# A change to a kernel

A Trainium2 kernel in Tile. Each change is traced through the code before it is run; then its result is given, and at the end why.

## The inputs

From the reference program:

~~~python
kernel_name = 'mk_seq_postln_d4_jaxref_r8_ac17f0'
~~~

The reference program's inputs, by name, type and shape:

~~~text
L0_attn_x: float32 [8, 256, 128]
L0_attn_ig_w: float32 [8, 16, 16]
L0_attn_ig_b: float32 [8, 16]
L0_attn_ag_w: float32 [8, 16, 16]
L0_attn_ag_b: float32 [8, 16]
L0_attn_a_param: float32 [128]
L0_ffn_wqkv: float32 [2, 128, 1536]
L0_ffn_q_scale: float32 [2, 64]
L0_ffn_k_scale: float32 [2, 64]
L0_ffn_wo: float32 [2, 512, 128]
L0_ffn_ln_g: float32 [2, 128]
L0_ffn_ln_b: float32 [2, 128]
L0_ffn_w1: float32 [2, 128, 682]
L0_ffn_b1: float32 [2, 682]
L0_ffn_w2: float32 [2, 341, 128]
L0_ffn_b2: float32 [2, 128]
L1_attn_W_in: float32 [128, 512]
L1_attn_conv_w: float32 [256, 1, 4]
L1_attn_conv_b: float32 [256]
L1_attn_W_xproj: float32 [256, 33]
L1_attn_w_dt: float32 [256]
L1_attn_b_dt: float32 [256]
L1_attn_A_log: float32 [256, 16]
L1_attn_D_param: float32 [256]
L1_attn_W_out: float32 [256, 128]
L1_ffn_w_router: float32 [128, 32]
L1_ffn_w_gate: float32 [32, 128, 128]
L1_ffn_w_up: float32 [32, 128, 128]
L1_ffn_w_down: float32 [32, 128, 128]
L2_attn_la_wqs: float32 [16, 128, 64]
L2_attn_la_wks: float32 [16, 128, 64]
L2_attn_la_wvs: float32 [16, 128, 64]
L2_attn_la_pw: float32 [1024, 128]
L2_attn_la_pb: float32 [128]
L2_attn_la_g: float32 [128]
L2_attn_la_b: float32 [128]
L2_attn_lf_w1: float32 [128, 512]
L2_attn_lf_b1: float32 [512]
L2_attn_lf_w2: float32 [512, 128]
L2_attn_lf_b2: float32 [128]
L2_attn_lf_g: float32 [128]
L2_attn_lf_b: float32 [128]
L2_attn_sa_wqs: float32 [16, 128, 64]
L2_attn_sa_wks: float32 [16, 128, 64]
L2_attn_sa_wvs: float32 [16, 128, 64]
L2_attn_sa_pw: float32 [1024, 128]
L2_attn_sa_pb: float32 [128]
L2_attn_sa_g: float32 [128]
L2_attn_sa_b: float32 [128]
L2_attn_pf_w1: float32 [128, 512]
L2_attn_pf_b1: float32 [512]
L2_attn_pf_w2: float32 [512, 128]
L2_attn_pf_b2: float32 [128]
L2_attn_pf_g: float32 [128]
L2_attn_pf_b: float32 [128]
L2_ffn_router_w: float32 [8, 128]
L2_ffn_rg: float32 [8, 128, 512]
L2_ffn_ru: float32 [8, 128, 512]
L2_ffn_rd: float32 [8, 512, 128]
L2_ffn_sg: float32 [128, 1024]
L2_ffn_su: float32 [128, 1024]
L2_ffn_sd: float32 [1024, 128]
L3_attn_w_qkv: float32 [128, 384]
L3_attn_w_o: float32 [128, 128]
L3_attn_log_xi: float32 [16]
L3_ffn_weight: float32 [128, 128]
L3_ffn_alpha: float32 [1]
L3_ffn_bias: float32 [128]
~~~

## The kernel

This version passes the check below. Parts that the changes do not touch are left out, as marked.

~~~python
from collections import deque
from contextlib import ExitStack, contextmanager
import numpy as np
import concourse.bass as bass
import concourse.tile as tile
from concourse import mybir
from concourse.masks import make_identity
from concourse._compat import with_exitstack
F32 = mybir.dt.float32
BF = mybir.dt.bfloat16
I32 = mybir.dt.int32
AF = mybir.ActivationFunctionType
# ... lines 13 to 16 left out
P = 128
B = 8
S = 256
T = B * S
NT = T // P
# ... lines 22 to 24 left out
def _vcols():
    n = 0
    def add(name, k=1):
# ... lines 28 to 53 left out
    add("bias")
# ... lines 55 to 58 left out
def _tables():
    f = np.float32
    cols, n = [], 0
    def add(name, a):
# ... lines 63 to 66 left out
        cols.append(a)
# ... lines 68 to 77 left out
    sgn = np.concatenate([-np.ones(32, f), np.ones(32, f)])[None, :]
    tiles = lambda a: a.reshape(2, P, 64).transpose(1, 0, 2).reshape(P, P)
# ... lines 80 to 83 left out
    cc, ss = np.ones((P, S), f), np.zeros((P, S), f)
# ... lines 85 to 93 left out
    add("place", np.where(i % 64 < 3, np.arange(S)[None] - P, 0))
# ... lines 95 to 102 left out
    st = np.zeros((P, T), f)
# ... lines 104 to 107 left out
    def madd(name, a):
# ... lines 109 to 112 left out
        mcols.append(a)
    def mask(bad):
# ... lines 115 to 117 left out
    madd("band", np.concatenate([mask((i < k0) | (i > k0 + 64)), mask((k0 < w) | (k0 > w + 64))], 1))
    madd("causal", mask(i < k0))
    madd("blk8", mask((i % 32) // 8 != k0[:, :32] // 8))
    madd("upto", (i <= k0).astype(f))
    _M["n"] = m
    return np.concatenate(cols, 1), np.concatenate(mcols, 1)
_TABLES = _tables()
def _layout(d):
# ... lines 126 to 128 left out
    out["x"] = d["L0_attn_x"].reshape(T, P).T
    vec = np.zeros((P, _V["n"]), f)
    def put(name, a):
        a = np.asarray(a).reshape(-1)
        k = (a.size + P - 1) // P
        for j in range(k):
            part = a[j * P : (j + 1) * P]
            vec[: part.size, _V[name] + j] = part
# ... lines 137 to 139 left out
    for l in range(2):
# ... lines 141 to 144 left out
        put(f"b2{l}", d["L0_ffn_b2"][l])
    put("convw", d["L1_attn_conv_w"].reshape(2, P, 4).transpose(0, 2, 1))
# ... lines 147 to 150 left out
    put("alog", d["L1_attn_A_log"].reshape(2, P, 16).transpose(0, 2, 1))
    for m in ("la", "sa"):
        for n in ("pb", "g", "b"):
            put(f"{m}_{n}", d[f"L2_attn_{m}_{n}"])
    for m in ("lf", "pf"):
        for n in ("b1", "b2", "g", "b"):
            put(f"{m}_{n}", d[f"L2_attn_{m}_{n}"])
    for r in range(3):
        vec[r::64, _V["lxi"] : _V["lxi"] + 4] = d["L3_attn_log_xi"].reshape(2, 8)[:, 1::2]
    put("alpha", np.repeat(d["L3_ffn_alpha"], P))
    put("bias", d["L3_ffn_bias"])
    out["vec"] = vec
    out["cst"], out["msk"] = _TABLES
    wg = np.zeros((P, 2, P), f)
    for h in range(8):
        r = slice(16 * h, 16 * h + 16)
        wg[r, 0, r] = d["L0_attn_ig_w"][h]
        wg[r, 1, r] = d["L0_attn_ag_w"][h]
    out["wg"] = wg.reshape(P, 2 * P)
    def chunks(w):
        k = (w.shape[0] + P - 1) // P
        a = np.zeros((k * P, w.shape[1]), f)
        a[: w.shape[0]] = w
        return a.reshape(k, P, -1).transpose(1, 0, 2).reshape(P, -1)
    scales = [d["L0_ffn_" + n] for n in ("q_scale", "k_scale")]
    out["qks"] = np.stack([a for s in scales for a in (s, np.roll(s, 32, 1))], 1).reshape(1, 512)
# ... lines 177 to 181 left out
    out["w0"] = np.concatenate(lay, 1)
    out["w1"] = np.concatenate(
        [d["L1_attn_W_in"], chunks(d["L1_attn_W_xproj"]), chunks(d["L1_attn_W_out"]), d["L1_ffn_w_router"], d["L2_ffn_router_w"].T], 1
    )
    for n in ("gate", "up", "down"):
        out[f"e1{n}"] = d[f"L1_ffn_w_{n}"]
    lay, ffn = [], []
    for a, m in (("la", "lf"), ("sa", "pf")):
        for n in ("wqs", "wks", "wvs"):
# ... lines 191 to 196 stand in the diff
    w = d["L3_attn_w_qkv"]
    pairs = w[:, :256].reshape(P, -1, 2)[:, :, ::-1].reshape(P, 256)
    out["w3"] = np.concatenate([w, pairs, d["L3_attn_w_o"], d["L3_ffn_weight"].T], 1)
    return {k: np.ascontiguousarray(v) for k, v in out.items()}
def interleave(gens, depth, lag, follow=None, follow_lag=0.0, extra=()):
    gens, live, t0 = list(gens), [], 0.0
    waiting, free, second = deque(), 0.0, [[0.0, g] for g in extra]
    while gens or live or second or waiting:
        while gens and len(live) < depth:
            live.append([t0, gens.pop(0)])
            t0 += lag
        while waiting and len(second) < 2:
            t, value = waiting.popleft()
            second.append([max(t, free), follow(value)])
# ... lines 211 to 214 left out
        except StopIteration as end:
# ... lines 216 to 220 left out
            if follow:
                waiting.append((t0, end.value))
class _Kernel:
    def __init__(self, ctx, tc, ins, out):
        self.tc, self.nc, self.ins, self.out = tc, tc.nc, ins, out
# ... lines 226 to 233 left out
        n = ins["w0"].shape[1] // 2
        self.w0 = self.scope.enter_context(tc.tile_pool(name="w0", bufs=1)).tile([P, 2, n], F32, name="w_local")
        self.x = self.xs.tile([P, T], F32, tag="x", name="x_in")
        nc.sync.dma_start(self.x, ins["x"])
# ... lines 238 to 240 left out
        self.one = const.tile([P, 1], F32, name="one")
        nc.gpsimd.memset(self.one, 1.0)
        self.wg = const.tile([P, 2, P], F32, name="wg")
        nc.sync.dma_start(self.wg, ins["wg"].rearrange("p (a b) -> p a b", a=2))
        self.vec = const.tile([P, _V["n"]], F32, name="vec")
        nc.sync.dma_start(self.vec, ins["vec"])
        self.rot = const.tile([P, 512], F32, name="rot_table")
        nc.sync.dma_start(self.rot, ins["cst"][:, slice(*_C["rot"])])
        r = slice(_C["iota32"][0], _C["start"][0])
        self.rt = const.tile([P, r.stop - r.start], F32, name="route_tables")
        nc.sync.dma_start(self.rt, ins["cst"][:, r])
        self.msk = const.tile([P, _M["n"]], BF, name="msk")
        nc.gpsimd.dma_start(self.msk, ins["msk"])
        self.ident = const.tile([P, P], F32, name="ident")
        make_identity(nc, self.ident)
        self.centre = const.tile([P, P], F32, name="centre")
        nc.vector.tensor_scalar(self.centre, self.ident, -1.0 / P, None, ALU.add)
        self.identb = const.tile([P, P], BF, name="identb")
        nc.vector.tensor_copy(self.identb, self.ident)
# ... lines 260 to 264 left out
        self.get1 = const.tile([P, NT], I32, name="get1")
        self.gate1 = const.tile([P, NT], F32, name="gate1")
        self.sum1 = const.tile([P, 32], BF, name="sum1")
        self.which1 = const.tile([P, 40], F32, name="which1")
        self.index1 = const.tile([P, 20], I32, name="index1")
        self.onesb = const.tile([P, P], BF, name="onesb")
        nc.gpsimd.memset(self.onesb, 1.0)
        for l in range(2):
            nc.sync.dma_start(self.w0[:, l, :], ins["w0"][:, l * n : (l + 1) * n])
        self.w1 = const.tile([P, ins["w1"].shape[1]], F32, name="w1")
        nc.sync.dma_start(self.w1, ins["w1"])
    def v(self, name, j=0, n=1):
        c = _V[name] + j
        return self.vec[:, c : c + n]
    def c(self, name):
        a, b = _C[name]
        r = _C["iota32"][0]
        return self.cst[:, a - 512 : b - 512] if a < r else self.rt[:, a - r : b - r]
    def m(self, name):
        a, b = _M[name]
        return self.msk[:, a:b]
    @contextmanager
    def banks(self, **tags):
        with self.tc.tile_pool(name="ps", bufs=1, space=PSUM) as self.ps:
            self.tags = tags
            yield
    def psum(self, tag="M", name="ps", n=512):
        return self.ps.tile([P, n], F32, tag=tag, name=name, bufs=self.tags[tag])
    def mm(self, out, lhsT, rhs, start=True, stop=True):
        return self.nc.tensor.matmul(out, lhsT, rhs, start=start, stop=stop)
    def issue_after(self, later, earlier):
        for i in later:
            self.tc.add_manual_dep(
                i.ins,
                earlier.ins.name,
                mybir.DependencyInfo(mybir.DependencyClass.NoSync, mybir.DependencyReason.DATA),
                reason="issue order",
            )
# ... lines 303 to 308 left out
    def layernorm_steps(self, pool, src, dst, eps=EPS, tag="ln", steps=False):
        nc = self.nc
        n = src.shape[-1]
        if not steps and n <= S:
            ps = self.psum(name="ln")
            xc, var = ps[:, 0:n], ps[:, S : S + n]
            self.mm(xc, self.centre, src)
            sq = pool.tile([P, n], F32, tag=tag + "sq", name="ln_sq", bufs=2)
            nc.scalar.activation(sq, xc, AF.Square)
            self.mm(var, self.mean, sq)
            rs = pool.tile([P, n], F32, tag=tag + "rs", name="ln_rs", bufs=2)
            nc.scalar.activation(rs, var, AF.Ln, bias=eps)
            nc.scalar.activation(rs, rs, AF.Exp, scale=-0.5)
            nc.vector.tensor_mul(dst, xc, rs)
            return
        mean = self.psum(name="ln_mean")[:, :n]
        self.mm(mean, self.mean, src)
        xc = pool.tile([P, n], F32, tag=tag + "xc", name="ln_xc")
        nc.vector.tensor_sub(xc, src, mean)
        sq = pool.tile([P, n], F32, tag=tag + "sq", name="ln_sq")
        nc.scalar.activation(sq, xc, AF.Square)
        yield
        var = self.psum(name="ln_var")[:, :n]
        self.mm(var, self.mean, sq)
        rs = pool.tile([P, n], F32, tag=tag + "rs", name="ln_rs")
        nc.scalar.activation(rs, var, AF.Ln, bias=eps)
# ... lines 335 to 348 left out
    def transposed(self, work, src, tag="pt"):
        pt = self.psum("B", "pt")
# ... lines 351 to 355 left out
    def rglru(self):
        nc, tc = self.nc, self.tc
        self.y = self.xs.tile([P, T], F32, tag="x", name="x_rglru")
        with tc.tile_pool(name="l0", bufs=1) as w, tc.tile_pool(name="l0t", bufs=2) as wk:
# ... lines 360 to 365 left out
    def rglru_group(self, b0, tiles, work):
        nc = self.nc
        cols = slice(b0 * S, (b0 + 4) * S)
# ... lines 369 to 372 left out
        flat = lambda a: a.rearrange("p b s -> p (b s)")
# ... lines 374 to 405 left out
    def softplus(self, pool, src, n, tag, scale=1.0, bias=0.0):
        nc = self.nc
        e = pool.tile([P, n], F32, tag=tag + "e", name="sp_e")
        nc.scalar.activation(e, src, AF.Abs, scale=scale, bias=bias)
        nc.scalar.activation(e, e, AF.Exp, scale=-1.0)
        l = pool.tile([P, n], F32, tag=tag + "l", name="sp_l")
        nc.scalar.activation(l, e, AF.Ln, bias=1.0)
# ... lines 413 to 416 left out
        nc.scalar.activation(t, src, AF.Relu, scale=scale, bias=bias)
# ... lines 418 to 424 left out
    def local_qk(self, l, h, w, rot, work, small, pools):
# ... lines 426 to 428 left out
        ts = []
        for n in range(2):
            for t in range(2):
                ps = self.psum("Q", "qk")
                self.mm(ps, h[:, t * P : (t + 1) * P], w[:, l, 512 * n : 512 * (n + 1)])
                sq = work.tile([P, 8, 64], F32, tag="qsq", name="qsq", bufs=1)
# ... lines 435 to 448 left out
            dst = pools.tile([P, 4, S], F32, tag="qk"[n], name="qk"[n])
            for t in range(2):
# ... lines 451 to 456 left out
                for c in range(4):
                    cols = slice(c * P, (c + 1) * P)
# ... lines 459 to 466 left out
    def local_attention(self, l, h, w, rot, work, small, pools):
# ... lines 468 to 477 left out
        for t in range(2):
            mask = self.m("band")[:, t * P : (t + 1) * P].unsqueeze(1).to_broadcast([P, 4, P])
# ... lines 480 to 514 left out
    def local_block(self, l, x, w, rot, work, small, pools):
# ... lines 516 to 518 left out
        w2 = w[:, l, 2730:3114].rearrange("p (c f) -> p c f", c=3)
# ... lines 520 to 523 left out
        ps = self.psum("M", "wo")
        for c in range(4):
            self.mm(ps[:, 0:S], wo[:, c, :], ot[:, c, :], c == 0, c == 3)
        x2 = work.tile([P, S], F32, tag="x2", name="x2", bufs=3)
# ... lines 528 to 536 left out
        part = lambda c: gs[c // 2][0 : size(c), c % 2 * S : (c % 2 + 1) * S]
# ... lines 538 to 543 left out
        ps = self.psum("M", "a")
# ... lines 545 to 550 left out
        ps = self.psum("M", "w2")
# ... lines 552 to 554 left out
        x3 = work.tile([P, S], F32, tag="x3", name="x3", bufs=3)
# ... lines 556 to 558 left out
    def mamba_sequence(self, b, x, y, na, das, work, scan):
# ... lines 560 to 563 left out
        flat = lambda a: a.rearrange("p c s -> p (c s)")
        tile = lambda name, bufs=1: work.tile([P, 2, S], F32, tag="ma_" + name, name=name, bufs=bufs)
        ps = self.psum("M", "xin").rearrange("p (c s) -> p c s", c=2)
        for c in range(2):
            self.mm(ps[:, c, :], win[:, c * P : (c + 1) * P], x)
        xc = tile("xc", 2)
# ... lines 570 to 576 left out
        ps = self.psum("M", "z")
# ... lines 578 to 584 left out
        ps = self.psum("M", "xps")
# ... lines 586 to 591 left out
        def rows(m):
            bc = scan.tile([P, 2, 2, S], F32, tag="bc", name="bc", bufs=3)
            for k in range(2):
                r = 1 + 16 * k + 2 * m
                src = xd[r : r + 2, :].rearrange("n s -> (n s)").unsqueeze(0).to_broadcast([P, 2 * S])
# ... lines 597 to 606 left out
        nc.scalar.activation(d, e, AF.Ln, bias=1.0)
# ... lines 608 to 636 left out
        ps = self.psum("M", "wout")[:, 0:S]
# ... lines 638 to 644 left out
        ps = self.psum("B", "rows")[:, 0:S]
# ... lines 646 to 654 left out
        ps = self.psum("M", "lg")[:, 0 : 2 * n]
# ... lines 656 to 660 left out
    def local_mamba(self):
        nc, tc = self.nc, self.tc
        self.rows = self.dram.tile([T, P], F32, name="rows1")
        w = self.w0
        with (
            tc.tile_pool(name="lo1", bufs=1) as one,
            tc.tile_pool(name="lo", bufs=2) as work,
            tc.tile_pool(name="los", bufs=6) as small,
            tc.tile_pool(name="lop", bufs=2) as pools,
        ):
            rot = one.tile([P, 2, 4, 2, 64], F32, name="rot")
            scales = pools.tile([P, 4, S], F32, tag="q", name="scales").rearrange("p a b -> p (a b)")[:, 0:512]
            nc.sync.dma_start(scales, self.ins["qks"].to_broadcast([P, 512]))
# ... lines 674 to 678 left out
            na = one.tile([P, 32], F32, name="na")
# ... lines 680 to 683 left out
            for i in range(3):
                d = one.tile([P, 2, 2, S], F32, name=f"da{i}")
                nc.gpsimd.memset(d[:, :, :, 0:1], 0.0)
                das.append(d)
            for l in range(2):
                w1 = w[:, l, 2048:2730]
                ps = self.psum("M", "b1")
# ... lines 691 to 700 left out
            tiles = [pools.tile([P, 4, S], F32, tag="hs", name="rg", bufs=3) for _ in range(3)]
            tiles.append(pools.tile([P, 4, S], F32, tag="bc", name="rg", bufs=3))
            def one_sequence(b):
                x = x0 = x_rglru[:, bass.ts(b, S)]
                for l in range(2):
                    x = yield from self.local_block(l, x, w, rot, work, small, pools)
# ... lines 707 to 712 left out
            def then(value):
# ... lines 714 to 716 left out
                return self.mamba_sequence(b, z, self.x, na, das, work, pools)
            interleave([one_sequence(b) for b in range(B)], 4, 24.0, then, 20.0, [self.rglru_group(4, tiles, work)])
            self.route1(0, 14, pools, small)
            self.route1(14, NT, pools, small)
        self.scope.close()
        self.fw = self.pool("fw")
        self.wmoe = self.pool("wmoe", 3)
        self.wf = self.fw.tile([P, 2, 1024], F32, name="w_ffn")
        nc.sync.dma_start(self.wf.rearrange("p l f -> p (l f)"), self.ins["wf"])
        self.cst = self.fw.tile([P, _C["iota32"][0] - 512], F32, name="cst")
        nc.sync.dma_start(self.cst, self.ins["cst"][:, 512 : _C["iota32"][0]])
        self.w3 = self.fw.tile([P, self.ins["w3"].shape[1]], F32, name="w3")
        nc.sync.dma_start(self.w3, self.ins["w3"])
    def first_best(self, pool, lg, iota, ne, tag):
        nc = self.nc
        shp = [P, NT, ne]
        io = iota.unsqueeze(1).to_broadcast(shp)
# ... lines 734 to 736 left out
        nc.vector.tensor_tensor(oh, lg, mx.unsqueeze(2).to_broadcast(shp), ALU.is_equal)
        nc.vector.tensor_tensor(oh, oh, io, ALU.mult)
        ix = pool.tile([P, NT], F32, name=tag + "ix")
        nc.vector.tensor_reduce(ix, oh, AX.X, ALU.min)
        nc.vector.tensor_tensor(oh, io, ix.unsqueeze(2).to_broadcast(shp), ALU.is_equal)
        return mx, ix, oh
    def places(self, pool, sel, ne):
        nc = self.nc
        shp = [P, NT, ne]
        sb = pool.tile(shp, BF, name="selb")
        nc.vector.tensor_copy(sb, sel)
        flat = sb.rearrange("p t e -> p (t e)")
        cum = self.psum(name="cum")[:, : NT * ne]
        self.mm(cum, self.m("upto"), flat)
        tot = self.psum(name="tot")[:, : NT * ne]
        self.mm(tot, self.onesb, flat)
# ... lines 753 to 758 left out
        flat = lambda a: a.rearrange("p e t -> p (e t)")
        nc.vector.tensor_tensor_scan(flat(run), flat(cont), flat(own), 0.0, ALU.mult, ALU.add)
        nc.vector.tensor_sub(run, run, own)
        pre = pool.tile(shp, F32, name="pre")
        nc.vector.tensor_add(pre, run.rearrange("p e t -> p t e"), cum.rearrange("p (t e) -> p t e", e=ne))
        return pre
    def slots(self, pool, pos_all, oh, ix, ne, cap, tag):
# ... lines 766 to 774 left out
        nc.vector.tensor_scalar(sl, ix, float(cap), float(nc_rows - 1), ALU.mult, ALU.add)
# ... lines 776 to 783 left out
    def route1(self, t0, t1, pools, small):
        nc = self.nc
        E, CAP, nb, n = 32, 80, 20, t1 - t0
        lg = self.lg1[t0 > 0]
        sm = small.tile([P, 8, n], F32, tag="route", name="route", bufs=2)
        mx, ix, pos, ok, sl, sc, part, gate = (sm[:, i, :] for i in range(8))
        each = lambda a, k: a.unsqueeze(2).to_broadcast([P, n, k])
        every = lambda a, k: a.unsqueeze(1).to_broadcast([P, n, k])
        def room(tag, name, dtype, *shape):
            k = int(np.prod(shape))
            t = pools.tile([P, 1024 * 4 // mybir.dt.size(dtype)], dtype, tag=tag, name=name)[:, 0 : n * k]
            if len(shape) == 1:
                return t.rearrange("p (t e) -> p t e", t=n)
            return t.rearrange("p (t a e) -> p t a e", t=n, a=shape[0])
        oh = room("q", "oh", F32, E)
        nc.vector.tensor_reduce(mx, lg, AX.X, ALU.max)
        nc.vector.tensor_tensor(oh, lg, each(mx, E), ALU.is_equal)
        nc.vector.tensor_tensor(oh, oh, every(self.c("iota32"), E), ALU.mult)
# ... lines 802 to 808 stand in the diff
        for t in range(n - 1):
            shp = [P, n - 1 - t, E]
            self.mm(cum[:, t + 1 :, :], self.onesb, sel[:, t : t + 1, :].to_broadcast(shp), False, t == n - 2)
        nc.vector.tensor_scalar(sl, ix, float(CAP), float(E * CAP - 1), ALU.mult, ALU.add)
        if not t0:
            with nc.allow_low_precision("whole numbers to 14"):
                nc.vector.tensor_reduce(self.sum1, sel.rearrange("p t e -> p e t"), AX.X, ALU.add)
        nc.vector.tensor_tensor(oh, cum, sel, ALU.mult)
        nc.vector.tensor_reduce(pos, oh, AX.X, ALU.add)
# ... lines 818 to 820 left out
        ge = room("q", "ge", F32, nb + 1)
        nc.vector.tensor_tensor(ge, each(sc, nb + 1), every(self.c("times128"), nb + 1), ALU.is_ge)
        nc.vector.tensor_reduce(part, ge[:, :, 1:nb], AX.X, ALU.add)
        nc.vector.scalar_tensor_tensor(part, part, -float(P), sc, ALU.mult, ALU.add)
        at = room("ot", "at", BF, P)
        for t in range(0, n, 4):
            k = min(4, n - t)
            shp = [P, k, P]
            nc.vector.tensor_tensor(
                at[:, t : t + k], self.c("iota128").unsqueeze(1).to_broadcast(shp), part[:, t : t + k].unsqueeze(2).to_broadcast(shp), ALU.is_equal
            )
        column = room("k", "column", F32, nb)
        nc.vector.tensor_sub(column, ge[:, :, 0:nb], ge[:, :, 1 : nb + 1])
# ... lines 834 to 840 stand in the diff
            nc.vector.tensor_copy(self.which1, which)
        else:
            w = self.which1
            nc.vector.tensor_add(w, w, which)
            nc.vector.scalar_tensor_tensor(w[:, 0:nb], w[:, nb:], float(P), w[:, 0:nb], ALU.mult, ALU.add)
            nc.vector.tensor_copy(self.index1, w[:, 0:nb])
        nc.vector.tensor_scalar(sl, sl, float(E * CAP - 1), None, ALU.min)
        nc.vector.tensor_copy(self.get1[:, t0:t1], sl)
        nc.vector.tensor_scalar(ok, pos, float(CAP), None, ALU.is_le)
        nc.vector.tensor_sub(lg, lg, each(mx, E))
# ... lines 851 to 854 left out
    def dispatch(self, pool, places, nrows):
        nc = self.nc
        nb = nrows // P
        which = self.psum(name="which")[:, 0 : 2 * nb]
        for i, place in enumerate(places):
            ge = pool.tile([P, NT, nb + 1], F32, name=f"ge{i}")
            each = lambda a, n: a.unsqueeze(2).to_broadcast([P, NT, n])
            every = lambda a, n: a.unsqueeze(1).to_broadcast([P, NT, n])
            nc.vector.tensor_tensor(ge, each(place, nb + 1), every(self.c("times128"), nb + 1), ALU.is_ge)
            part = pool.tile([P, NT], F32, name=f"part{i}")
            nc.vector.tensor_reduce(part, ge[:, :, 1:nb], AX.X, ALU.add)
            nc.vector.scalar_tensor_tensor(part, part, -float(P), place, ALU.mult, ALU.add)
            column = pool.tile([P, NT, nb], F32, name=f"column{i}")
            nc.vector.tensor_sub(column, ge[:, :, 0:nb], ge[:, :, 1 : nb + 1])
            value = pool.tile([P, NT, 2, nb], BF, name=f"value{i}")
            nc.vector.tensor_scalar(value[:, :, 0, :], column, self.c("number"), None, ALU.mult)
            nc.vector.tensor_mul(value[:, :, 1, :], column, each(self.c("tile"), nb))
            at = pool.tile([P, NT, P], BF, name=f"at{i}")
            for h in range(4):
                t = slice(4 * h, 4 * h + 4)
                shp = [P, 4, P]
                nc.vector.tensor_tensor(
                    at[:, t], self.c("iota128").unsqueeze(1).to_broadcast(shp), part[:, t].unsqueeze(2).to_broadcast(shp), ALU.is_equal
                )
            for t in range(NT):
                self.mm(which, at[:, t, :], value[:, t].rearrange("p a b -> p (a b)"), i == 0 and t == 0, i == len(places) - 1 and t == NT - 1)
        token = pool.tile([P, nb], F32, name="token")
        nc.vector.tensor_scalar(token, which[:, nb:], float(P), None, ALU.mult)
        nc.vector.tensor_add(token, token, which[:, 0:nb])
        index = pool.tile([P, nb], I32, name="index")
        nc.vector.tensor_copy(index, token)
        return index
    def rows_of(self, pool, rows, index):
        nc = self.nc
        nb = index.shape[-1]
        nrows = nb * P
        read = lambda i: self.gather(pool, rows, index, i, "row", 12)
        got = [read(i) for i in range(12)]
        bt = pool.tile([P, nrows], F32, name="bt")
        def group(g):
            ps = self.psum("B", "bt")
            for j in range(4):
                nc.tensor.transpose(ps[:, j * P : (j + 1) * P], got[4 * g + j], self.ident)
            nc.any.tensor_copy(bt[:, bass.ts(g, 512)], ps)
            got.extend(read(i) for i in range(len(got), min(len(got) + 4, nb)))
        return bt, group
    def gather(self, pool, buf, get, t, tag, bufs=None):
        r = pool.tile([P, P], F32, tag=tag, name="got", **({"bufs": bufs} if bufs else {}))
        self.nc.gpsimd.indirect_dma_start(
            out=r,
            out_offset=None,
            in_=buf,
            in_offset=bass.IndirectOffsetOnAxis(ap=get[:, t : t + 1], axis=0),
        )
        return r
    def moe1(self):
        nc, tc = self.nc, self.tc
        E, CAP = 32, 80
        def weights(g):
            w = self.wmoe.tile([P, 3, 4, P], F32, tag="w", name="w_moe1")
            for k, n in enumerate(("gate", "up", "down")):
                nc.sync.dma_start(w[:, k], self.ins[f"e1{n}"][4 * g : 4 * g + 4].rearrange("e h f -> h e f"))
            return w
        ws = [weights(g) for g in range(3)]
        with (
            tc.tile_pool(name="m1", bufs=1) as one,
# ... lines 921 to 926 stand in the diff
            bt, group = self.rows_of(one, self.rows, self.index1)
            groups = 0
            ybuf = self.ybuf1 = self.dram.tile([E * CAP, P], F32, name="ybuf1")
            yv = ybuf.rearrange("(e c) d -> c e d", c=CAP)
            for g in range(E // 4):
                w = ws.pop(0) if ws else weights(g)
                while 512 * groups < 4 * CAP * (g + 1):
                    group(groups)
                    groups += 1
                pg, pu = self.psum("A", "pg"), self.psum("A", "pu")
                for k, pp in enumerate((pg, pu)):
# ... lines 938 to 951 left out
    def fold(self, w, name, pool):
        nc = self.nc
        wqt, wkt, wvt, pw = (w[:, 1024 * j : 1024 * (j + 1)].rearrange("p (c f) -> p c f", c=8) for j in range(4))
        kq = pool.tile([P, 16, P], F32, name=name + "_kq")
        vp = pool.tile([P, 4, 4, P], F32, name=name + "_vp")
        for r in range(2):
            for lhs, rhs, which in ((wkt, wqt, 0), (wvt, pw, 1)):
                banks = [self.psum("M", "fold") for _ in range(2)]
                for c in range(4):
                    for j in range(2):
                        rows = slice(64 * j, 64 * j + 64)
                        self.mm(banks[j][:, c * P : (c + 1) * P], lhs[rows, 4 * r + c, :], rhs[rows, 4 * r + c, :])
                for j in range(2):
                    g = 2 * r + j
                    if which == 0:
                        nc.scalar.mul(kq[:, 4 * g : 4 * g + 4, :].rearrange("p a b -> p (a b)"), banks[j], 0.125)
                    else:
                        nc.vector.tensor_copy(vp[:, :, g, :], banks[j].rearrange("p (a b) -> p a b", a=4))
        ps = self.psum(name="less")
        for c in range(8):
# ... lines 972 to 990 stand in the diff
        mv = small.tile([P, 2, 2], F32, tag="mv", name="mv")
        for t in range(2):
            nc.vector.bn_stats(st[:, t, :], ps[:, t, :])
            nc.vector.bn_aggr(mv[:, t, :], st[:, t, :])
        rs = small.tile([P, 2], F32, tag="rs", name="rs")
        nc.scalar.activation(rs, mv[:, :, 1], AF.Ln, bias=EPS)
        nc.scalar.activation(rs, rs, AF.Exp, scale=-0.5)
        z = work.tile([P, 2, P], F32, tag=tag, name="z")
        for t in range(2):
            nc.vector.tensor_scalar(z[:, t, :], ps[:, t, :], mv[:, t, 0:1], rs[:, t : t + 1], ALU.subtract, ALU.mult)
        return z
    def by_channel(self, z):
        zt = self.psum("B", "zt")
# ... lines 1004 to 1012 stand in the diff
            for i in range(2):
                ps = self.psum("K", "kps")
                for j in range(2):
                    self.mm(ps[:, j * S : (j + 1) * S], kq[:, 4 * g + 2 * i + j, :], x)
                nc.scalar.copy(k[:, 2 * i : 2 * i + 2, :].rearrange("p a b -> p (a b)"), ps)
            kp.append(k)
            yield 1.2
        cols = [[slice(P * t + 32 * c, P * t + 32 * c + 32) for c in range(4)] for t in range(2)]
        rows = [slice(32 * c, 32 * c + 32) for c in range(4)]
        es = []
        for t in range(2):
            sc = self.psum("A", "sc")
            sc3 = sc.rearrange("p (h k) -> p h k", h=16)
            if mask is not None:
                for c in range(4):
                    self.mm(sc3[rows[c]], self.identb[:, rows[c]], mask.unsqueeze(1).to_broadcast([P, 16, 32]), True, False)
            for g in range(4):
                for c in range(4):
                    first = mask is None and g == 0
                    self.mm(sc3[rows[c], 4 * g : 4 * g + 4, :], x[:, cols[t][c]], kp[g][:, :, cols[t][c]], first, g == 3)
# ... lines 1033 to 1035 left out
            nc.vector.tensor_tensor(e, sc3, nm.unsqueeze(2).to_broadcast([P, 16, 32]), ALU.subtract)
# ... lines 1037 to 1041 left out
            nc.gpsimd.tensor_tensor(e, e, rc.unsqueeze(2).to_broadcast([P, 16, 32]), ALU.mult)
            es.append(e)
            yield 1.0
        vs = []
        for t in range(2):
            v = pools.tile([P, 4, 4, P], F32, tag="vs", name="vs", bufs=3)
            for c in range(4):
                ps = self.psum("K", "vps")
                for j in range(4):
                    self.mm(ps[rows[j], :], x[:, cols[t][c]], vp[:, j, :, :])
                copy = nc.scalar.copy if c % 2 else nc.vector.tensor_copy
                copy(v[:, c, :, :].rearrange("p a b -> p (a b)"), ps)
# ... lines 1054 to 1070 stand in the diff
        w1 = w[:, 0:512]
        w2 = w[:, 512:1024].rearrange("p (c f) -> p c f", c=4)
        h = work.tile([P, 4, S], F32, tag="fh", name="fh")
        for i in range(2):
            ps = self.psum("K", "hps")
            for j in range(2):
                c = 2 * i + j
                self.mm(ps[:, j * S : (j + 1) * S], w1[:, c * P : (c + 1) * P], x)
# ... lines 1079 to 1093 stand in the diff
        w = self.wf
        y = self.xs.tile([P, T], F32, tag="x", name="x_chunked")
        self.rows = self.dram.tile([T, P], F32, name="rows2")
# ... lines 1097 to 1103 stand in the diff
            tc.tile_pool(name="chp", bufs=2) as pools,
            tc.tile_pool(name="prep", bufs=1) as prep,
        ):
            def affine(z, name, tag, view=None):
                zt = self.by_channel(z)
                x = work.tile([P, S], F32, tag=tag, name="x_" + name)
# ... lines 1110 to 1153 stand in the diff
                self.logits(b, y, self.w1[:, 866:874], self.lg2[:, 2 * b : 2 * b + 2, :])
                yield 1.0
            interleave([one_sequence(b) for b in range(B)], 3, 18.0, extra=[self.typed_weights(prep)])
        self.x = y
    def moe2(self):
        nc, tc = self.nc, self.tc
        E, CAP = 8, 320
        x = self.x
        y = self.xs.tile([P, T], F32, tag="x", name="x_moe2")
        def weights(e):
            w = self.wmoe.tile([P, 3, 512], F32, tag="w", name="w_moe2")
            nc.sync.dma_start(w[:, 0, :], self.ins["e2rg"][e])
            nc.sync.dma_start(w[:, 1, :], self.ins["e2ru"][e])
            nc.sync.dma_start(w[:, 2, :].rearrange("p (c h) -> p c h", c=4), self.ins["e2rd"][e].rearrange("(c p) h -> p c h", p=P))
            return w
        ws = [weights(e) for e in range(3)]
        with (
            tc.tile_pool(name="m2", bufs=1) as one,
            tc.tile_pool(name="m2w", bufs=2) as work,
        ):
            wsh = one.tile([P, 3, 1024], F32, name="w_shared")
            nc.sync.dma_start(wsh[:, 0, :], self.ins["e2sg"])
            nc.sync.dma_start(wsh[:, 1, :], self.ins["e2su"])
            nc.sync.dma_start(wsh[:, 2, :].rearrange("p (c h) -> p c h", c=8), self.ins["e2sd"].rearrange("(c p) h -> p c h", p=P))
            lg = self.lg2
            rs = one.tile([P, NT], F32, name="rs")
            nc.scalar.activation(rs, self.ssq, AF.Ln, scale=1.0 / P, bias=float(np.finfo(np.float32).eps))
            nc.scalar.activation(rs, rs, AF.Exp, scale=-0.5)
            nc.vector.tensor_tensor(lg, lg, rs.unsqueeze(2).to_broadcast([P, NT, E]), ALU.mult)
            m1, i1, o1 = self.first_best(one, lg, self.c("iota8"), E, "b1")
            nc.vector.scalar_tensor_tensor(lg, o1, NEG, lg, ALU.mult, ALU.add)
            m2, i2, o2 = self.first_best(one, lg, self.c("iota8"), E, "b2")
            sel = one.tile([P, NT, E], F32, name="sel")
            nc.vector.tensor_add(sel, o1, o2)
            pos = self.places(one, sel, E)
            place1, get1, ok1 = self.slots(one, pos, o1, i1, E, CAP, "s1")
            place2, get2, ok2 = self.slots(one, pos, o2, i2, E, CAP, "s2")
            bt, group = self.rows_of(one, self.rows, self.dispatch(one, [place1, place2], E * CAP))
# ... lines 1192 to 1199 left out
            def shared(i, half=lambda m, d: None):
                cs = bass.ts(i, 512)
# ... lines 1202 to 1212 left out
                s = one.tile([P, 512], F32, name=f"s{i}")
                nc.vector.tensor_add(s, acc, x[:, cs])
                ss.append(s)
# ... lines 1216 to 1218 left out
            ybuf = self.dram.tile([E * CAP, P], F32, name="ybuf2")
            groups = 0
            for e in range(E):
                w = ws.pop(0) if ws else weights(e)
# ... lines 1223 to 1235 left out
                for i, n in enumerate((P, P, CAP - 2 * P)):
# ... lines 1237 to 1243 left out
            got = [[self.gather(one, ybuf, get, t, f"got{k}{t}") for k, get in enumerate((get1, get2))] for t in range(NT)]
            backs = []
            def combine(m, d):
                ps = self.psum("B", "back")
                for j in range(4):
                    t = 4 * len(backs) + j
                    r1, r2 = got[t]
                    i1 = nc.vector.tensor_scalar(r1, r1, m1[:, t : t + 1], None, ALU.mult)
                    i2 = nc.vector.scalar_tensor_tensor(r1, r2, m2[:, t : t + 1], r1, ALU.mult, ALU.add)
                    self.issue_after([i1, i2], d)
                    self.issue_after([nc.tensor.transpose(ps[:, j * P : (j + 1) * P], r1, self.ident)], m)
                s = ss[len(backs)]
                nc.vector.tensor_add(s, s, ps)
                backs.append(s)
# ... lines 1258 to 1263 left out
            for i in range(4):
                cs = bass.ts(i, 512)
# ... lines 1266 to 1271 left out
        nc.vector.tensor_reduce(ab, wt, AX.X, ALU.add, apply_absolute_value=True)
        ps = self.psum()
# ... lines 1274 to 1284 left out
    def typed_weights(self, pool):
        nc = self.nc
        yield 150.0
        self.we = self.ternary_weights(pool, self.fw)
        ix = pool.tile([P, 4], F32, name="ix")
        nc.scalar.activation(ix, self.v("lxi", 0, 4), AF.Exp, scale=-1.0)
        self.decay = self.fw.tile([P, 4, S], BF, name="decay")
        rows = self.c("row3")
        for h in range(2):
# ... lines 1294 to 1300 stand in the diff
                nc.vector.tensor_copy(part, full)
                nc.vector.tensor_sub(full, full, part)
                if i == 0:
                    nc.vector.tensor_scalar(decay, part, rows[:, 0:1], None, ALU.mult)
                else:
                    nc.vector.scalar_tensor_tensor(decay, part, rows[:, i : i + 1], decay, ALU.mult, ALU.add)
    def typed_inputs(self, xb, vm, work):
        nc = self.nc
        rot = []
        for n in range(2):
            ps = self.psum("M", "proj")
            self.mm(ps[:, 0:S], self.w3[:, n * P : (n + 1) * P], xb)
            self.mm(ps[:, S:512], self.w3[:, 384 + n * P : 384 + (n + 1) * P], xb)
# ... lines 1314 to 1318 left out
            rot.append(t1)
# ... lines 1320 to 1322 left out
        for i in (0, 4):
            shp = [P, 4, S]
            nc.gpsimd.tensor_tensor(
                km[:, i : i + 4, :], k.unsqueeze(1).to_broadcast(shp), self.c("sel8")[:, i : i + 4].unsqueeze(2).to_broadcast(shp), ALU.mult
            )
        yield
        ps = self.psum("M", "v")
        for t in range(2):
            self.mm(ps[:, t * P : (t + 1) * P], xb[:, t * P : (t + 1) * P], self.w3[:, 256:384])
# ... lines 1332 to 1337 left out
    def typed_scores(self, unit, q, km, decay, last):
# ... lines 1339 to 1341 left out
        half = [slice(64 * j, 64 * j + 64) for j in range(2)]
        line = [self.mm(sc[:, j], q[h, t * P : (t + 1) * P], km[h, r0:r1, 0:keys], True, False) for j, h in enumerate(half)]
        for j, h in enumerate(half):
            line.append(self.mm(sc[:, j, 1::2, :], self.onesb[h, :], decay[h, r0 // 2 : r1 // 2, 0:keys], False, False))
        for j in range(2):
            line.append(self.mm(sc[:, j, :, keys - P : keys], self.identb, self.m("causal").unsqueeze(1).to_broadcast([P, nr, P]), False, True))
        for i in line:
            if last is not None:
                self.issue_after([i], last)
            last = i
        return sc, last
    def typed_softmax(self, unit, sc, work, small):
# ... lines 1354 to 1361 left out
        for i in reversed(range(n)):
            nc.scalar.activation(e[:, i, :], sc[:, i, :], AF.Exp, bias=nm[:, i : i + 1], accum_out=sm[:, i : i + 1])
        rc = small.tile([P, n], F32, tag="rc", name="rc")
        nc.vector.reciprocal(rc, sm)
        nc.gpsimd.tensor_tensor(e, e, rc.unsqueeze(2).to_broadcast([P, n, keys]), ALU.mult)
# ... lines 1367 to 1370 left out
    def typed_outputs(self, unit, pts, vm, o, last):
        t, r0, r1 = unit
        for i in range(4):
            r, kt = r0 + i // (t + 1), i % (t + 1)
            for j, pt in enumerate(pts):
                m = self.mm(
                    o[64 * j : 64 * j + 64, t * P : (t + 1) * P],
                    vm[:, kt, r * P + 64 * j : r * P + 64 * j + 64],
                    pt[:, i, :],
# ... lines 1380 to 1382 left out
                if last is not None:
                    self.issue_after([m], last)
    def typed(self):
        nc, tc = self.nc, self.tc
        with (
            tc.tile_pool(name="ty1", bufs=1) as one,
            tc.tile_pool(name="ty", bufs=2) as work,
            tc.tile_pool(name="tys", bufs=6) as small,
        ):
            we, decay = self.we, self.decay
            vms = []
            for i in range(2):
                vm = one.tile([P, 2, 8 * 136], F32, name=f"vm{i}")
                nc.gpsimd.memset(vm, 0.0)
                vms.append(vm)
            def after(b, o):
                cs = bass.ts(b, S)
# ... lines 1400 to 1402 left out
                ps = self.psum("M", "wo")
# ... lines 1404 to 1407 left out
                yield from self.layernorm_steps(work, s, s, steps=True)
                ps = self.psum("M", "lin")
                self.mm(ps[:, 0:S], we, s)
                s2 = work.tile([P, S], F32, tag="s2", name="s2")
                nc.vector.scalar_tensor_tensor(s2, ps[:, 0:S], self.v("bias"), s, ALU.add, ALU.add)
                yield
                yield from self.layernorm_steps(work, s2, s2, steps=True)
                nc.sync.dma_start(self.out[:, cs], s2)
            inputs = {}
            def before(b):
                inputs[b] = yield from self.typed_inputs(self.x[:, bass.ts(b, S)], vms[b % 2], work)
            units = [(b, u) for b in range(B) for u in [(0, 0, 4), (0, 4, 8)] + [(1, r, r + 2) for r in range(0, 8, 2)]]
# ... lines 1420 to 1424 left out
            for i in range(n + 3):
                last = pts = None
                if i >= 3:
                    pts = self.typed_transposed(es.pop(i - 3), work)
# ... lines 1429 to 1435 left out
                if 0 <= i - 1 < n:
                    es[i - 1] = self.typed_softmax(units[i - 1][1], scs.pop(i - 1), work, small)
# ... lines 1438 to 1461 left out
def kernel(**inputs):
# ... lines 1463 to 1466 left out
    ins = {
# ... lines 1468 to 1474 left out
~~~

## The check

Each version is built for the chip and then run in the instruction-level simulator with its race detector on. The run must end, and the outputs must be finite and agree with the reference within bounds. A version can fail by a data race, a semaphore race, a deadlock, NaN or inf, wrong values, a read of memory that it has not written, or a refusal by the build. The simulator fills memory that was never written with NaN and refuses most reads of bytes that still belong to an earlier tile. Tile gives a tile its slot at its first write; tiles of one tag take their slots in the order in which the code first writes them, while other ready work may be reordered; a deadlock over slots is found when the kernel is built.

## Change 1, to the kernel above

~~~diff
--- before.py
+++ after.py
@@ -191,6 +191,9 @@
             lay.append(chunks(d[f"L2_attn_{a}_{n}"].transpose(0, 2, 1).reshape(1024, P)))
         lay.append(chunks(d[f"L2_attn_{a}_pw"]))
         ffn += [d[f"L2_attn_{m}_w1"], chunks(d[f"L2_attn_{m}_w2"])]
+    rows = np.zeros((96, 4, P), f)
+    rows[::32] = np.stack([d["L2_attn_" + n] for n in ("la_pb", "lf_b2", "sa_pb", "pf_b2")])
+    out["b2"] = rows.reshape(96, 4 * P)
     out["w2"], out["wf"] = np.concatenate(lay, 1), np.concatenate(ffn, 1)
     for n in ("rg", "ru", "rd", "sg", "su", "sd"):
         out["e2" + n] = d["L2_ffn_" + n]
@@ -802,7 +805,7 @@
         nc.vector.tensor_reduce(ix, oh, AX.X, ALU.min)
         sel = room("k", "sel", BF, E)
         nc.vector.tensor_tensor(sel, every(self.c("iota32"), E), each(ix, E), ALU.is_equal)
-        cum = self.psum("M", "cum")[:, 0 : n * E].rearrange("p (t e) -> p t e", e=E)
+        cum = self.psum("Q", "cum")[:, 0 : n * E].rearrange("p (t e) -> p t e", e=E)
         self.mm(cum, self.m("upto"), sel, True, False)
         if t0:
             self.mm(cum, self.onesb, every(self.sum1, E), False, False)
@@ -834,7 +837,7 @@
         value = room("ot", "value", BF, 2, nb)
         nc.vector.tensor_scalar(value[:, :, 0, :], column, self.c("number"), None, ALU.mult)
         nc.vector.tensor_mul(value[:, :, 1, :], column, each(self.c("tile")[:, t0:t1], nb))
-        which = self.psum("M", "which")[:, 0 : 2 * nb]
+        which = self.psum("Q", "which")[:, 0 : 2 * nb]
         for t in range(n):
             self.mm(which, at[:, t, :], value[:, t].rearrange("p a b -> p (a b)"), t == 0, t == n - 1)
         if not t0:
@@ -921,6 +924,7 @@
             tc.tile_pool(name="m1w", bufs=3) as work,
             tc.tile_pool(name="raw", bufs=1) as raw,
         ):
+            self.bias_rows(one)
             wr = raw.tile([P, 2, 4096], F32, name="w_attn")
             for l in range(2):
                 nc.scalar.dma_start(wr[:, l, :], self.ins["w2"][:, l * 4096 : (l + 1) * 4096])
@@ -972,19 +976,25 @@
             self.mm(ps[:, :P], wvt[:, c, :], pw[:, c, :], c == 0, c == 7)
         res = pool.tile([P, P], F32, name=name + "_res")
         nc.vector.tensor_sub(res, self.ident, ps[:, :P])
-        bias = pool.tile([P, P], F32, name=name + "_bias")
-        nc.vector.tensor_scalar(bias, self.ident, self.v(name + "_pb"), None, ALU.mult)
-        return kq, vp, res, bias
+        return kq, vp, res
     def fold_layers(self, w):
         nc = self.nc
-        self.ones = self.fw.tile([P, P], F32, name="ones")
-        nc.gpsimd.memset(self.ones, 1.0)
-        self.fws, self.fbs = [], []
-        for l, (a, m) in enumerate((("la", "lf"), ("sa", "pf"))):
-            self.fws.append(self.fold(w[:, l, :], a, self.fw))
-            fb = self.fw.tile([P, P], F32, name=m + "_bias")
-            nc.vector.tensor_scalar(fb, self.ident, self.v(m + "_b2"), None, ALU.mult)
-            self.fbs.append(fb)
+        self.fws = [self.fold(w[:, l, :], a, self.fw) for l, a in enumerate(("la", "sa"))]
+    def bias_rows(self, pool):
+        nc = self.nc
+        full = pool.tile([96, 4 * P], F32, name="bias_full")
+        nc.sync.dma_start(full, self.ins["b2"])
+        self.bias = self.fw.tile([96, 4, P], BF, name="bias_rows")
+        flat = self.bias.rearrange("p i d -> p (i d)")
+        part = pool.tile([96, 4 * P], BF, name="bias_part")
+        for i in range(3):
+            r = slice(32 * i, 32 * i + 32)
+            nc.vector.tensor_copy(part, full)
+            nc.gpsimd.tensor_copy(flat[r], part[r])
+            if i < 2:
+                nc.vector.tensor_sub(full, full, part)
+    def add_bias(self, out, i):
+        self.mm(out[:, 0:2, :], self.onesb[0:96, :], self.bias[:, i : i + 1, :].to_broadcast([96, 2, P]), True, False)
     def normed(self, ps, work, small, tag):
         nc = self.nc
         st = small.tile([P, 2, 6], F32, tag="st", name="st")
@@ -1004,9 +1014,9 @@
         for t in range(2):
             self.nc.tensor.transpose(zt[:, t * P : (t + 1) * P], z[:, t, :], self.ident)
         return zt[:, :S]
-    def mha(self, x, fw, mask, name, work, small, pools):
-        nc = self.nc
-        kq, vp, res, bias = fw
+    def mha(self, x, fw, mask, bias, work, small, pools):
+        nc = self.nc
+        kq, vp, res = fw
         kp = []
         for g in range(4):
             k = pools.tile([P, 4, S], F32, tag="kp", name="kp", bufs=8)
@@ -1054,17 +1064,16 @@
             vs.append(v)
             yield 2.0
         out = self.psum("M", "out").rearrange("p (t d) -> p t d", t=4)
+        self.add_bias(out, bias)
         for t in range(2):
             pt = self.transposed(work, es[t].rearrange("p g k -> p (g k)"))
             for g in range(4):
                 for c in range(4):
-                    self.mm(out[rows[c], t, :], pt[:, g, rows[c]], vs[t][:, c, g, :], g == 0, False)
-            for lhs, rhs in ((None, res), (self.ones, bias)):
-                for c in range(4):
-                    self.mm(out[rows[c], t, :], x[:, cols[t][c]] if lhs is None else lhs[:, rows[c]], rhs, False, lhs is not None)
-            yield 1.5
+                    self.mm(out[rows[c], t, :], pt[:, g, rows[c]], vs[t][:, c, g, :], False, False)
+            for c in range(4):
+                self.mm(out[rows[c], t, :], x[:, cols[t][c]], res, False, t == 1)
         z = self.normed(out[:, 0:2, :], work, small, "z")
-        yield 2.5
+        yield 5.5
         return z
     def ffn(self, x, w, name, bias, work, small):
         nc = self.nc
@@ -1079,15 +1088,14 @@
                 nc.scalar.activation(h[:, c, :], ps[:, j * S : (j + 1) * S], AF.Relu, bias=self.v(name + "_b1", c))
         yield 2.5
         out = self.psum("M", "out").rearrange("p (t d) -> p t d", t=4)
+        self.add_bias(out, bias)
         for t in range(2):
             ts = slice(t * P, (t + 1) * P)
             for c in range(4):
-                self.mm(out[:, t, :], h[:, c, ts], w2[:, c, :], c == 0, False)
-            self.mm(out[:, t, :], x[:, ts], self.ident, False, False)
-            self.mm(out[:, t, :], self.ones, bias, False, True)
-        yield 1.5
+                self.mm(out[:, t, :], h[:, c, ts], w2[:, c, :], False, False)
+            self.mm(out[:, t, :], x[:, ts], self.ident, False, t == 1)
         z = self.normed(out[:, 0:2, :], work, small, "z")
-        yield 2.5
+        yield 4.0
         return z
     def chunked(self):
         nc, tc = self.nc, self.tc
@@ -1097,7 +1105,6 @@
         cp = lambda a: a.rearrange("d (c p) -> d p c", c=8)
         pc = lambda a: a.rearrange("d (p c) -> d p c", c=8)
         there = lambda src, dst: (cp(src), pc(dst))
-        back = lambda src, dst: (pc(src), cp(dst))
         with (
             tc.tile_pool(name="ch", bufs=3) as work,
             tc.tile_pool(name="chs", bufs=6) as small,
@@ -1110,44 +1117,59 @@
                 src, dst = view(zt, x) if view else (zt, x)
                 nc.vector.tensor_scalar(dst, src, self.v(name + "_g"), self.v(name + "_b"), ALU.mult, ALU.add)
                 return x
+            got = []
+            def results(b):
+                got.extend(self.gather(work, self.ybuf1, self.get1, 2 * b + j, "got", 6) for j in range(2))
+            for b in range(3):
+                results(b)
             def combined(b):
                 ps = self.psum("B", "back")
                 for j in range(2):
                     t = 2 * b + j
-                    r = self.gather(work, self.ybuf1, self.get1, t, "got", 4)
+                    r = got[t]
                     nc.vector.tensor_scalar(r, r, self.gate1[:, t : t + 1], None, ALU.mult)
                     nc.tensor.transpose(ps[:, j * P : (j + 1) * P], r, self.ident)
-                s = work.tile([P, S], F32, tag="xc", name="xc", bufs=2)
-                nc.vector.scalar_tensor_tensor(s, self.x[:, bass.ts(b, S)], 2.0, ps[:, 0:S], ALU.mult, ALU.add)
+                if b + 3 < B:
+                    assert len(got) == 2 * b + 6
+                    results(b + 3)
+                s = work.tile([P, S], F32, tag="xc", name="xc", bufs=1)
+                self.combined = nc.vector.scalar_tensor_tensor(s, self.x[:, bass.ts(b, S)], 2.0, ps[:, 0:S], ALU.mult, ALU.add)
                 yield 3.0
-                x = work.tile([P, S], F32, tag="xb", name="x_moe1", bufs=4)
+                x = work.tile([P, S], F32, tag="xb", name="x_moe1", bufs=5)
                 self.layernorm(work, s, x)
                 yield 2.0
                 return x
+            ready = {}
             def one_sequence(b):
                 cs = bass.ts(b, S)
-                xb = yield from combined(b)
-                z = yield from self.mha(xb, self.fws[0], None, "la", work, small, pools)
+                if b not in ready:
+                    ready[b] = yield from combined(b)
+                xb = ready.pop(b)
+                z = yield from self.mha(xb, self.fws[0], None, 0, work, small, pools)
+                nc.scalar.activation(xb, xb, AF.Identity, bias=self.v("pf_b"))
                 x1 = affine(z, "la", "x1")
                 yield 1.0
-                z = yield from self.ffn(x1, w[:, 0, :], "lf", self.fbs[0], work, small)
+                z = yield from self.ffn(x1, w[:, 0, :], "lf", 1, work, small)
                 x2 = affine(z, "lf", "x2", there)
                 yield 1.0
-                z = yield from self.mha(x2, self.fws[1], self.m("blk8"), "sa", work, small, pools)
+                z = yield from self.mha(x2, self.fws[1], self.m("blk8"), 2, work, small, pools)
                 x3 = affine(z, "sa", "x1")
                 yield 1.0
-                z = yield from self.ffn(x3, w[:, 1, :], "pf", self.fbs[1], work, small)
-                x4 = affine(z, "pf", "x2", back)
+                if b + 3 < B:
+                    ready[b + 3] = yield from combined(b + 3)
+                z = yield from self.ffn(x3, w[:, 1, :], "pf", 3, work, small)
+                zt = self.by_channel(z)
+                x4 = work.tile([P, S], F32, tag="x2", name="x_pf")
+                nc.vector.scalar_tensor_tensor(cp(x4), pc(zt), self.v("pf_g"), cp(xb), ALU.mult, ALU.add)
                 yield 1.0
                 out = self.psum("M", "out").rearrange("p (t d) -> p t d", t=4)
                 for t in range(2):
-                    self.mm(out[:, t, :], x4[:, t * P : (t + 1) * P], self.ident, True, False)
-                    self.mm(out[:, t, :], xb[:, t * P : (t + 1) * P], self.ident, False, True)
+                    nc.tensor.transpose(out[:, t, :], x4[:, t * P : (t + 1) * P], self.ident)
                 z = self.normed(out[:, 0:2, :], work, small, "z")
                 self.put_rows(b, z.rearrange("p t d -> p (t d)"))
                 yield 3.0
                 for t in range(2):
-                    sq = work.tile([P, P], F32, tag="xsq", name="xsq", bufs=2)
+                    sq = work.tile([P, P], F32, tag="xsq", name="xsq", bufs=1)
                     nc.scalar.activation(sq, z[:, t, :], AF.Square, accum_out=self.ssq[:, 2 * b + t : 2 * b + t + 1])
                 nc.any.tensor_copy(y[:, cs], self.by_channel(z))
                 yield 1.0
@@ -1294,7 +1316,8 @@
             decay = self.decay[:, 2 * h : 2 * h + 2, :]
             full = self.rot.rearrange("p (i s) -> p i s", i=2)
             for i in range(2):
-                nc.vector.tensor_scalar(full[:, i, :], self.c("place"), ix[:, 2 * h + i : 2 * h + i + 1], None, ALU.mult)
+                i = nc.vector.tensor_scalar(full[:, i, :], self.c("place"), ix[:, 2 * h + i : 2 * h + i + 1], None, ALU.mult)
+                self.issue_after([i], self.combined)
             part = pool.tile([P, 2, S], BF, tag="part", name="decay_part")
             for i in range(3):
                 yield 5.0
~~~

### Trace

1. Hunks, in order.
 - `_layout` adds `b2`, [96, 512].
 - `route1` moves `cum` and `which` from PSUM tag M to Q.
 - `moe1` calls `self.bias_rows(one)`.
 - `fold` and `fold_layers` drop the diagonal bias tiles, `self.ones` and `self.fbs`. `bias_rows` and `add_bias` are new.
 - `mha` and `ffn` open the `out` bank with `add_bias`, drop the later starts and bias matmuls, and merge yields.
 - `chunked` prefetches gathers (tag `got`, 4 to 6), sets `xc` 2 to 1, `xb` 4 to 5 and `xsq` 2 to 1, calls `combined(b + 3)` early, fuses the residual into x4 and uses PE transposes.
 - `typed_weights` adds an issue edge to `self.combined`.

2. `b2` values. `rows[::32]` selects partitions 0, 32 and 64, shape [3, 4, 128], and a stack of four 128-vectors broadcasts onto it. Each vector fills one column of `vec` in the old code (`self.v(name + "_pb")`, no j), so its size is 128. All other rows are zero. The `ins` construction is left out, so registration of `b2` cannot be seen.

3. `bias_rows`. The DMA writes all 96 partitions of `full`.
 - i=0: `part` = bf16(full), `flat[0:32]` takes it, and `full` becomes the residual.
 - i=1: `flat[32:64]` takes the second piece, and `full` is reduced again.
 - i=2: `flat[64:96]` takes the third piece, with no subtraction.
 Every partition of `self.bias` is therefore written. The GpSimd copies stay on the same partitions in SBUF. Does the next `tensor_copy(part, full)` overwrite `part` under GpSimd? Both are accesses to one tracked tile, so the write waits for the read. `self.fw` exists: it is made at the end of `local_mamba`, and `self.wf` in the same pool is still read in `chunked`.

4. `add_bias`. lhsT is `onesb[0:96]` [96, 128] and rhs is [96, 2, 128] by a zero step, both bf16 and starting at partition 0. The product gives hi+mid+lo of bias[d] at every token for t=0 and 1. Mixing a bf16 matmul with fp32 ones in one group already occurs in `sc` (`identb` with the mask). The output is 256 fp32 columns, within one bank.

5. Bits in `mha`. `start=True` in `add_bias` covers 128 partitions, hence all four quadrants of the bank, and sets the bits of columns 0 to 255. The following writes `out[rows[c], t, :]` with start False add, as the Trainium skill's PSUM page says of a set bit. No later start touches that bank before `normed`: the transposes inside the t loop go to a `pt` tile of tag B. Could a later matmul be issued before the bias? It overlaps the bias write, so the dependency holds it, and matmuls land in issue order.

6. Stop flags. For t=0 no matmul has stop True now. The same page measures `last_mm` as without effect, and `cum` already closes only its last columns. In `ffn`, c=0..3 and the identity add onto the bias, with the sum unchanged from before.

7. Row tiles. K=96 starts at row 0, like the K=128 matmuls. Could the two meet in one bank as different row tiles? Both span the array from row 0 and use the same row groups 0 to 2, so neither sits in a separate disjoint row tile; the small column tiles write disjoint quadrants of the bank, which the PSUM page allows.

8. `route1` on Q. `local_qk` uses `self.psum("Q", "qk")` through `local_block`, under the banks open for this stage, so the tag exists with 512-column tiles. `cum` needs 14*32 = 448 columns and `which` 40. In the printed lines `cum` is last read by `tensor_tensor(oh, cum, sel)`, before `which` is first written, so even a single slot would cycle.

9. Gathers. Before the loop, `results(0..2)` fill got[0..5], six slots. `combined(0)` scales and transposes got[0] and got[1], then `results(3)` allocates got[6] and got[7] over those slots, after every accessor of them is written in the code. `combined(4)` wants len 14 and frees got[8], got[9] for tiles 14 and 15. `combined(5..7)` add none, and the list ends at 16, enough for t=15.

10. Does the assert hold under interleaving? The yields before the early call sum as follows: combined 5, `mha` 4.8+2+4+5.5 = 16.3, then 1, `ffn` at least 6.5, 1, 16.3, 1, about 47. Sequences 0, 1 and 2 start at 0, 18 and 36, so combined(0,1,2) run at 0, 18, 36 and combined(3,4,5) at about 47, 65, 83. Sequence 0 ends near 64, so sequence 3 begins there (or with time 54) and reaches combined(6) at 96 or later; combined(7) follows about 18 later. If scheduling follows the least time, the order is 0..7; the selection lines are left out. `ready[3]` is set before sequence 0 ends, so sequence 3 pops it.

11. Slots. `xc` with one buffer: s lives from its write to `layernorm`, 3.0 later. The closest pair is 36 to 39 and 47, no overlap; even an overlap would not block the first s's reader. `xb`: tile 5 (at 83) needs the slot of tile 0, last read before 64. Tile 6 (96 or later) needs tile 1, read by about 77. Five slots serve.

12. Residual. `activation(xb, xb, AF.Identity, bias=pf_b)` is written after `mha` has read xb in scores, values and `res`. Then x4 = zt*g + (xb + pf_b), with `cp(x4)`, `pc(zt)`, `cp(xb)`: the old `back` mapping, with xb in x4's own layout. One operand is PSUM and one SBUF, legal on VectorE. The two transposes give x4 transposed, equal to the old identity products' sum. Each t fills its own columns and nothing accumulates.

13. `typed_weights`. The right-hand side uses i before it is rebound, and the `for` resets it. `self.combined` is set at time 0, while this code follows `yield 150.0`. Both ends are VectorE instructions, and the target is already traced, so, slot waits apart, no cycle.

14. Removed names. No printed line still reads `self.ones`, `self.fbs` or `back(`. Part of the ternary code is left out and cannot be searched. Space: `fw` loses five 512 B tiles and gains 1 KiB; `m1` gains 3 KiB; `ch` changes by +1-1+1-0.5 KiB. The totals cannot be formed.

15. Weighing: no followed suspicion ends in a fault. The riskiest new access is the accumulation in `out` with no start of its own; `self.add_bias(out, bias)` with start True over both t closes it. The remaining doubt is in the unseen lines (input registration, interleave order, space). The forecast is a pass.

Verdict before the run: it passes the check (chance of passing: 83 in 100).

### Result

The version passed the check.

## Why change 1 passed

A near version deadlocked:

~~~text
DeadlockException: Deadlock detected!
Tile w_moe2_11620 (needed by I-11621, InstDMACopy from kernel.py::1189) is waiting for a slot of tag 'w' of pool 'wmoe' (bufs=3); all of that tag's slots are held by w_moe2_11097, w_moe2_11101, w_moe2_11105.
Tile out_8338 (needed by I-8339, InstMatmult from kernel.py::1169) is waiting for a slot of tag 'M' of pool 'ps' (bufs=2); all of that tag's slots are held by out_8248, out_8282.
If the tiles on a line above must be live at the same time, raise bufs= for their tag or give some of them another tag.
  line 1496, in kernel: with tile.TileContext(nc) as tc:
~~~

From that version to this one:

~~~diff
--- before.py
+++ after.py
@@ -1072,8 +1072,7 @@
                     self.mm(out[rows[c], t, :], pt[:, g, rows[c]], vs[t][:, c, g, :], False, False)
             for c in range(4):
-                self.mm(out[rows[c], t, :], x[:, cols[t][c]], res, False, True)
-            yield 1.5
+                self.mm(out[rows[c], t, :], x[:, cols[t][c]], res, False, t == 1)
         z = self.normed(out[:, 0:2, :], work, small, "z")
-        yield 2.5
+        yield 5.5
         return z
     def ffn(self, x, w, name, bias, work, small):
@@ -1095,8 +1094,7 @@
             for c in range(4):
                 self.mm(out[:, t, :], h[:, c, ts], w2[:, c, :], False, False)
-            self.mm(out[:, t, :], x[:, ts], self.ident, False, True)
-        yield 1.5
+            self.mm(out[:, t, :], x[:, ts], self.ident, False, t == 1)
         z = self.normed(out[:, 0:2, :], work, small, "z")
-        yield 2.5
+        yield 4.0
         return z
     def chunked(self):
~~~

The fragile place is the life of an `out` tile of PSUM tag M, which the message gives two slots. In this version nothing yields between `self.add_bias(out, bias)` and `z = self.normed(out[:, 0:2, :], work, small, "z")`: each tile is opened, filled and read in one stretch, and the time is spent afterwards in `yield 5.5` and `yield 4.0`.

The near version had `yield 1.5` in between, in `mha` after each t. With three sequences interleaved, two tiles could stand open while a third sequence wrote its own. The message shows this: `out_8338` waits while `out_8248` and `out_8282` hold both slots. By counting printed lines, the waiting matmul is likely `nc.tensor.transpose(out[:, t, :], ...)` at the end of `one_sequence`.

The likely closing of the cycle is the stated rule that tiles of one tag are first written in code order. That third tile's `normed` follows at once, so its `st` comes before the `st` of the two held tiles, whose release needs their own `normed`. The `w_moe2` line is likely a consequence.

The earlier passing kernel also yielded there. Its phases likely differed: by the printed yields, the early `combined(b + 3)` moves the first final `out` from 54.6 to 59.6.

The trace in hindsight. The forecast was right, but the place that mattered was not tested. Step 1 lists "merge yields", and no later step asks how many tag-M `out` tiles can be open at once. Step 15 names the accumulation in `out` as riskiest; the near version has the same `add_bias` opening and failed over slots. No step's statement is false: the recount gives 47.1, 64.6 and 96.1 for step 10, 448 columns in step 8, and 3 KiB for `m1` in step 14. Steps 2, 10 and 14 rested on left-out lines (input registration, the order chosen by `interleave`, space); the pass settles these for the simulator and build. The bit and row-tile reasoning of steps 5 to 7 was not run on a chip.

To carry over. When interleaved generators share a PSUM tag, count the tiles that can be open across each yield between first write and last read, and check whether a held tile's release needs another tag's slot in code order behind the waiting tile.
